# A change to a kernel

A Trainium2 kernel in raw Bass. Each change is traced through the code before it is run; then its result is given, and at the end why.

## The inputs

The reference program's inputs, by name, type and shape:

~~~text
L0_attn_hidden_states: float32 [2, 512, 512]
L0_attn_in_proj_w: float32 [18560, 512]
L0_attn_conv_w: float32 [10240, 1, 4]
L0_attn_conv_b: float32 [10240]
L0_attn_dt_bias: float32 [128]
L0_attn_A_log: float32 [128]
L0_attn_D: float32 [128]
L0_attn_norm_w: float32 [8192]
L0_attn_out_proj_w: float32 [512, 8192]
L0_ffn_base_W: float32 [512, 512]
L0_ffn_gate_W: float32 [28, 512]
L0_ffn_lora_A: float32 [28, 8, 512]
L0_ffn_lora_B: float32 [28, 512, 8]
~~~

## The kernel

This version passes the check below. Parts that the changes do not touch are left out, as marked.

~~~python
from contextlib import ExitStack
import concourse.bass as bass
from concourse import mybir
ALU = mybir.AluOpType
ACT = mybir.ActivationFunctionType
F32 = mybir.dt.float32
F32R = mybir.dt.float32r
BF16 = mybir.dt.bfloat16
U32 = mybir.dt.uint32
P = 128
BATCH = 2
SEQ = 512
HID = 512
HEADS = 128
HEAD_DIM = 64
GROUPS = 8
STATE = 128
# ... lines 18 to 24 left out
CHUNKS = SEQ // P
STEPS = 2 * CHUNKS
HALF_HEADS = HEADS // GROUPS // 2
HALF_CH = HALF_HEADS * HEAD_DIM
HT = HALF_CH // P
LORA = EXPERTS * RANK
ROUTED = 256
LT = 2
LP = LORA // LT
CUM_ROWS = 3
PAR = 50 + 5 * HT
TILE_STEPS = [[("x1", 2)], [("x1", 3)], [("b", 0)], [("c", 0), ("x0", 0)],
              [("x0", 1)], [("x0", 2), ("x0", 3)], [("x1", 0)], [("x1", 1)]]
LAST_TILE_STEPS = [[("x1", 2)], [("x1", 3)], [], [], [], [], [], []]
FIRST_TILES = [("b", 0), ("c", 0), ("x0", 0), ("x0", 1), ("x0", 2), ("x0", 3), ("x1", 0), ("x1", 1)]
PAR_OF = {("x1", t): 5 * t for t in range(4)} | {("b", 0): 20, ("c", 0): 25} | {
    ("x0", t): 30 + 5 * t for t in range(4)}
PAR_D, PAR_NORM = 50, 50 + 3 * HT
# ... lines 43 to 56 left out
RING = 3
RING_G = ring_order(False)
RING_LAST = ring_order(True)
HALF_0_TILES = FIRST_TILES.index(("x1", 0))
# ... lines 61 to 67 left out
CREDIT = 2
def layer_kernel(nc, x_in, w_xbc, w_dt, w_gate, w_out, w_base, w_routed, w_lora_b, params,
                 dt_bias, a_log, ident_in, tri_in, rows_rhs_in, rows_lhs_in, expert_ids, out):
    cum_dram = nc.dram_tensor("cum_rows", [HEADS, CUM_ROWS, SEQ], BF16, kind="Internal").ap()
    with ExitStack() as ctx:
        def sb(name, shape, dt=F32):
            return ctx.enter_context(nc.sbuf_tensor(name, shape, dt))
        def ps(name, shape):
            return ctx.enter_context(nc.psum_tensor(name, shape, F32))
        def sem(name):
            return ctx.enter_context(nc.semaphore(name))
        ident = sb("ident", [P, P])
        tri = sb("tri", [P, P])
        ones = sb("ones", [P, P])
        xn_hi = sb("xn_hi", [P, KT, SEQ], F32R)
        xn_lo = sb("xn_lo", [P, KT, SEQ], F32R)
        acc = sb("acc", [P, CHUNKS, HID])
        part = sb("part", [P, CHUNKS, HID])
# ... lines 86 to 95 stand in the diff
        tile_lo = sb("tile_lo", [P, 2, KT * P], F32R)
        load_raw = sb("load_raw", [P, 4, HID])
        wg_hi = sb("wg_hi", [P, KT, HALF_CH], F32R)
        wg_lo = sb("wg_lo", [P, KT, HALF_CH], F32R)
        wo_hi = sb("wo_hi", [P, HT, HID], F32R)
        wo_lo = sb("wo_lo", [P, HT, HID], F32R)
        par_next = sb("par_next", [P, PAR])
        par = sb("par", [P, PAR])
        conv = sb("conv", [P, 2, SEQ])
        conv_tanh = sb("conv_tanh", [P, 2, SEQ])
        rows_rhs = sb("rows_rhs", [P, 2, HALF_HEADS * P], BF16)
        rows_lhs = sb("rows_lhs", [P, 2, P], BF16)
        decay = sb("decay", [P, HALF_HEADS, P])
        mix = sb("mix", [P, HALF_HEADS, P])
        mix_hi = sb("mix_hi", [P, HALF_HEADS, P], BF16)
        mix_lo = sb("mix_lo", [P, HALF_HEADS, P], BF16)
# ... lines 112 to 125 stand in the diff
        y_sq = sb("y_sq", [P, HALF_CH])
        yt_hi = sb("yt_hi", [P, HT, P], F32R)
        yt_lo = sb("yt_lo", [P, HT, P], F32R)
        gate_tanh = sb("gate_tanh", [P, HALF_CH])
        gate = sb("gate", [P, 2, HALF_CH])
# ... lines 131 to 157 left out
        ring = ps("ring", [P, RING, 512])
        ps_diff = ps("ps_diff", [P, HALF_HEADS, P])
        ps_x = ps("ps_x", [P, 512])
        ps_y = ps("ps_y", [P, 512])
        ps_s = ps("ps_s", [P, 512])
        routed = ps_diff[:, :, :].rearrange("p (c a) i -> p c (a i)", a=ROUTED // P)
        hg = mix[:, :, :].rearrange("p h i -> p (h i)")[:, 0:CHUNKS * LORA].rearrange("p (c n) -> p c n", c=CHUNKS)
        hg_t = conv_tanh[0:LP, :, :].rearrange("p a (c t i) -> p (a c) t i", c=2, t=LT)
        fin = decay[:, :, :].rearrange("p (c a) i -> p c (a i)", c=2)
        consts_in, consts_done = sem("consts_in"), sem("consts_done")
        x_loaded, cum_stored = sem("x_loaded"), sem("cum_stored")
        par_in, par_done = sem("par_in"), sem("par_done")
        tile_in = [sem("tile_in0"), sem("tile_in1")]
        tile_hi_done, tile_lo_done = sem("tile_hi_done"), sem("tile_lo_done")
        load_in = sem("load_in")
        gate_hi_done, gate_lo_done = sem("gate_hi_done"), sem("gate_lo_done")
        wout_scaled, wout_hi_done = sem("wout_scaled"), sem("wout_hi_done")
        wout_lo_first, wout_lo_done = sem("wout_lo_first"), sem("wout_lo_done")
        rows_in = [sem("rows_in0"), sem("rows_in1")]
# ... lines 177 to 194 stand in the diff
        ln2_var, ln2_pow = sem("ln2_var"), sem("ln2_pow")
        turned, turned_hi, turned_lo = sem("turned"), sem("turned_hi"), sem("turned_lo")
        dve_link, a_exp = sem("dve_link"), sem("a_exp")
        dt_abs, dt_exp, dt_w, dt_ln, dt_a = (sem(n) for n in ("dt_abs", "dt_exp", "dt_w", "dt_ln", "dt_a"))
        dt_biased, dt_turned = sem("dt_biased"), sem("dt_turned")
        cum_ready, cum_exps, cum_sub, cum_split = sem("cum_ready"), sem("cum_exps"), sem("cum_sub"), sem("cum_split")
        acc_zeroed = sem("acc_zeroed")
        routed_ready, base_last = sem("routed_ready"), sem("base_last")
        top_done, prob_exp, hg_done, hg_turned, hgt_done = (
            sem(n) for n in ("top_done", "prob_exp", "hg_done", "hg_turned", "hgt_done"))
        res_in, fin_done, out_stored = sem("res_in"), sem("fin_done"), sem("out_stored")
        def done(b, g, s, back=0):
            return g * STEPS + (CREDIT + b * GROUPS * STEPS + s - back + 1)
        def carried(b, g, s):
            n = 2 * (CHUNKS - 1)
            return g * n + (b * GROUPS * n + (s // CHUNKS) * (CHUNKS - 1) + s % CHUNKS + 1)
# ... lines 211 to 215 left out
        def tile_no(b, g, s, i, last):
            steps = LAST_TILE_STEPS if last else TILE_STEPS
            return g * TILES_G + (b * TILES_B + TILES_PRO + sum(map(len, steps[:s])) + i)
# ... lines 219 to 221 left out
        def ring_no(b, g, key, last):
            local = (RING_LAST if last else RING_G)[key]
            return g * len(RING_G) + (b * RING_B + len(RING_PRO) + local)
        def ring_slot(b, key, last):
            return ring_no(b, GROUPS - 1 if last else 0, key, last) % RING
        def first_no(b, i):
            return b * TILES_B + 1 + i
        def ring_pro(b, key):
            return b * RING_B + RING_PRO[key]
        def ring_epi(b, key):
            return (b + 1) * RING_B - len(RING_EPI) + RING_EPI[key]
        def half_no(b, g, h):
            return g * 2 + (b * 2 * GROUPS + h + 1)
        def gate_no(b, g, h):
            return g * 2 + (b * (2 * GROUPS + 2) + h + 1)
        def load_no(b, g, k):
# ... lines 238 to 243 stand in the diff
            return g * STEPS + (b * GROUPS * STEPS + s + 1)
        def chunk(c):
            return slice(c * P, (c + 1) * P)
        def heads(g, s):
            return bass.ds(g * (2 * HALF_HEADS) + (s // CHUNKS) * HALF_HEADS, HALF_HEADS)
# ... lines 249 to 252 left out
        def f(ap):
            return ap.bitcast(F32)
# ... lines 255 to 261 left out
        def is_last(last, s):
            return last and s == STEPS - 1
# ... lines 264 to 269 left out
        def _(sp):
# ... lines 271 to 279 left out
            def load_rows(b, g, s):
                sp.wait_ge(diff_done, done(b, g, s, 2))
                hb = g * 2 + s // CHUNKS
                rows = cum_dram[bass.ds(hb * HALF_HEADS, HALF_HEADS)]
# ... lines 284 to 295 left out
            def load(src, split, value):
                sp.wait_ge(split, value)
                sp.dma_start(load_raw[:, :, :].rearrange("p a n -> p (a n)"), src).then_inc(load_in, 16)
# ... lines 299 to 302 left out
            def load_first(b):
                if b:
                    sp.wait_ge(par_done, par_no(b - 1, GROUPS - 1))
                sp.dma_start(par_next[:, :], params[0]).then_inc(par_in, 16)
                n = b * TILES_B
                if b:
                    sp.wait_ge(tile_lo_done, n - 1)
                sp.dma_start(tile_raw[:, n % 2, :], w_dt).then_inc(tile_in[n % 2], 16)
                n = first_no(b, 0)
                if b:
                    load_tile(b, FIRST_TILES[0], n, n % 2, 0)
                    load(w_gate[0], gate_lo_done, b * (2 * GROUPS + 2))
                else:
                    sp.dma_start(tile_raw[:, n % 2, :], w_xbc[2 * HT]).then_inc(tile_in[n % 2], 16)
                    sp.dma_start(load_raw[:, :, :].rearrange("p a n -> p (a n)"), w_gate[0]).then_inc(load_in, 16)
                load_tile(b, FIRST_TILES[1], n + 1, (n + 1) % 2, 0)
            load_first(0)
            for b in range(BATCH):
                for i in range(2, len(FIRST_TILES)):
                    n = first_no(b, i)
                    load_tile(b, FIRST_TILES[i], n, n % 2, group_of(FIRST_TILES[i], -1))
                    if i == 2:
                        load(w_out[0], gate_lo_done, gate_no(b, 0, 0))
                        sp.wait_ge(par_done, par_no(b, -1))
                        sp.dma_start(par_next[:, :], params[1]).then_inc(par_in, 16)
                sp.wait_ge(cum_split, b + 1)
                sp.dma_start(cum_dram, cum_parts[:, :, :]).then_inc(cum_stored, 16)
                sp.wait_ge(cum_stored, 16 * (b + 1))
                load_rows(b, 0, 0)
                n = tile_no(b, 0, 0, 0, False)
                load_tile(b, TILE_STEPS[0][0], n, n % 2, 0)
                def body(g, last):
                    for s in range(STEPS):
                        if not is_last(last, s):
# ... lines 337 to 340 left out
                        if s == 1:
                            sp.wait_ge(wout_lo_first, half_no(b, g, 0))
                            load(pick_half(w_gate, g, 1), wout_lo_done, half_no(b, g, 0))
                            if not last:
                                sp.wait_ge(par_done, par_no(b, g))
# ... lines 346 to 372 left out
        def _(pe):
            def product(dst, pairs_lhs, pairs_rhs, group=False):
                n = len(pairs_lhs)
                for k, ((lh, ll), (rh, rl)) in enumerate(zip(pairs_lhs, pairs_rhs)):
                    nc.tensor.matmul(dst, lh, rh, start=(k == 0), stop=False)
                    nc.tensor.matmul(dst, lh, rl, start=False, stop=False)
                    last = nc.tensor.matmul(dst, ll, rh, start=False, stop=(k == n - 1 and not group))
                return last
# ... lines 381 to 411 left out
            def turn_normed(i, c):
# ... lines 413 to 415 left out
                bank = (ps_x, ps_y)[i % 2]
# ... lines 417 to 419 left out
            for b in range(BATCH):
# ... lines 421 to 447 left out
                for c in range(CHUNKS):
                    if c == 0:
                        pe.wait_ge(conv_done, first_no(b, 1) - b)
                    r = ring_pro(b, ("bg", c))
                    bg_product(c, r, r % RING)
                def open_step(g, s):
                    h, c = (s // CHUNKS) % 2, s % CHUNKS
                    pe.wait_ge(rows_in[s % 2], g * (32 * STEPS // 2) + 32 * (b * GROUPS * STEPS // 2 + s // 2 + 1))
                    pe.wait_ge(decay_done, done(b, g, s, 1))
                    for q in range(2):
                        last = nc.tensor.matmul(ps_diff[:, 4 * q:4 * q + 4, :].rearrange("p h i -> p (h i)"),
                                                rows_lhs[:, s % 2, :], rows_rhs[:, s % 2, 512 * q:512 * (q + 1)],
                                                start=True, stop=True)
                    last.then_inc(diff_done, 1)
                    pe.wait_ge(xs_done, done(b, g, s, 1))
                    for t in range(HT):
                        last = nc.tensor.transpose(ps_x[:, chunk(t)], x_cm[:, h, t, chunk(c)], ident[:, :])
# ... lines 465 to 478 stand in the diff
                open_step(0, 0)
                for i in range(HALF_0_TILES, len(FIRST_TILES)):
                    first_tile(i)
                open_sum(0, 0)
                def body(g, last_group):
                    steps = LAST_TILE_STEPS if last_group else TILE_STEPS
# ... lines 485 to 497 stand in the diff
                            cols = slice(j * HEAD_DIM, (j + 1) * HEAD_DIM)
                            for m, xx in ((mix_hi, xs_hi), (mix_hi, xs_lo), (mix_lo, xs_hi)):
                                last = nc.tensor.matmul(ps_y[:, cols], m[:, j, :], xx[:, cols], start=False,
                                                        stop=(m is mix_lo), skip_group_check=True)
                        last.then_inc(ydiag_ready, 1)
                        if not is_last(last_group, s):
                            if s == CHUNKS - 1:
                                pe.wait_ge(conv_done, tile_no(b, g, 1, 0, last_group) - b)
                            if s == STEPS - 1:
                                pe.wait_ge(conv_done, tile_no(b, g, STEPS - 3, 1, False) - b)
# ... lines 508 to 512 left out
                            key = ("gate", s)
                            gate_product((c + 1) % CHUNKS, ring_no(b, g, key, last_group), ring_slot(b, key, last_group))
                        if s >= CHUNKS and not last_group:
                            if s == CHUNKS:
                                pe.wait_ge(conv_done, tile_no(b, g, 3, 0, False) - b)
                            key = ("bg", s)
# ... lines 519 to 523 left out
                        for i, tile in enumerate(steps[s]):
                            if i == 1:
                                carry(g, s + 1)
                            key = ("tile", s, i)
# ... lines 528 to 537 left out
                        key = ("out", s)
# ... lines 539 to 573 left out
        def _(act):
# ... lines 575 to 577 left out
            def hi_load(dst, value, tiles=range(KT), width=HID):
                act.wait_ge(load_in, value)
                for k in tiles:
                    src = load_raw[:, k, :] if width == HID else \
                        load_raw[:, 0:2, :].rearrange("p a n -> p (a n)")[:, k * width:(k + 1) * width]
                    nc.scalar.activation(dst[:, k, 0:width], src, ACT.Copy).then_inc(gate_hi_done, 1)
            def scale_wout(value, norm, tiles=range(HT)):
                act.wait_ge(load_in, value)
                for t in tiles:
                    nc.scalar.activation(load_raw[:, t, :], load_raw[:, t, :], ACT.Copy,
                                         scale=norm[:, t:t + 1]).then_inc(wout_scaled, 1)
            def hi_wout(n, q):
                act.wait_ge(wout_scaled, n * HT)
                nc.scalar.activation(wo_hi[:, 2 * q:2 * q + 2, :], load_raw[:, 2 * q:2 * q + 2, :],
                                     ACT.Copy).then_inc(wout_hi_done, 1)
            def scale_conv(tile, r, bank, buf):
                o = PAR_OF[tile]
                act.wait_ge(ring_full, r + 1)
                nc.scalar.activation(conv[:, buf, :], ring[:, bank, :], ACT.Identity,
                                     bias=par[:, o + 4:o + 5], scale=par[:, o + 3:o + 4]).then_inc(conv_scaled, 1)
            def tanh_conv(r, buf):
                act.wait_ge(ring_free, r + 1)
                nc.scalar.activation(conv_tanh[:, buf, :], conv[:, buf, :], ACT.Tanh).then_inc(conv_tanh_done, 1)
# ... lines 601 to 610 stand in the diff
                                     ACT.Copy).then_inc(turned_hi, 1)
            for q in (decay_done, xs_hi_done, mix_hi_done, sq_done, yt_hi_done):
                act.sem_inc(q, CREDIT)
            act.wait_ge(consts_in, 16 * 8)
            nc.scalar.activation(a_b[:, :], alog_b[:, :], ACT.Exp).then_inc(a_exp, 1)
            for b in range(BATCH):
                def first_tile(i):
# ... lines 618 to 620 left out
                    elif b:
                        act.wait_ge(conv_done, n - 2 - b + (i == 0))
                    hi_tile(n % 2, 16 * (n // 2 + 1))
                def first_scale(i):
                    n = first_no(b, i)
                    r = ring_pro(b, ("tile", i))
                    if n - 2 - b > 0:
                        act.wait_ge(conv_done, n - 2 - b)
# ... lines 629 to 658 left out
                nc.scalar.activation(chunk_dec[:, :, :].rearrange("p c h -> p (c h)"), ps_s[:, :],
                                     ACT.Exp).then_inc(cum_exps, 1)
                for i in range(3, HALF_0_TILES):
# ... lines 662 to 664 left out
                    if i == 4:
                        act.wait_ge(cum_sub, b + 1)
                        nc.scalar.activation(end_dec[:, :, :].rearrange("p c h -> p (c h)"), out_tmp[:, :],
                                             ACT.Exp).then_inc(cum_exps, 1)
                        r = ring_pro(b, ("gate",))
                        tanh_gate(r, r % RING)
                act.wait_ge(par_in, 16 * (b * (GROUPS + 1) + 2))
                scale_wout(load_no(b, 0, 0), par_next[:, PAR_NORM:])
# ... lines 673 to 685 stand in the diff
                    nc.scalar.activation(xs_hi[:, :], xs[:, :], ACT.Copy).then_inc(xs_hi_done, 1)
# ... lines 687 to 706 stand in the diff
                n = tile_no(b, 0, 0, 0, False)
                hi_tile(n % 2, 16 * (n // 2 + 1))
                def body(g, last):
# ... lines 710 to 724 stand in the diff
                            hi_xs(g, s + 1)
                            tanh_gate(ring_no(b, g, ("gate", s), last), ring_slot(b, ("gate", s), last))
                        act.wait_ge(y_turned, done(b, g, s))
                        nc.scalar.activation(yt_hi[:, :, :].rearrange("p t i -> p (t i)"), ps_y[:, :],
                                             ACT.Copy).then_inc(yt_hi_done, 1)
                        act.wait_ge(y_done, done(b, g, s))
                        act.wait_ge(sq_done, done(b, g, s, 1))
                        nc.scalar.activation(y_sq[:, :], y[:, :], ACT.Square, scale=GROUP_CH ** -0.5,
                                             accum_out=ssq[:, s:s + 1]).then_inc(sq_done, 1)
                        if c == CHUNKS - 2:
                            hi_load(wg_hi, load_no(b, g, 2 * h + 1), range(1))
                        if not is_last(last, s):
# ... lines 737 to 751 stand in the diff
                            if s == CHUNKS - 1:
                                scale_wout(load_no(b, g, 2), par[:, PAR_NORM + HT:], tiles)
                            if s == STEPS - 1:
# ... lines 755 to 762 left out
                act.wait_ge(ring_full, ring_no(b, GROUPS - 1, ("out", STEPS - 1), True) + 1)
# ... lines 764 to 767 left out
                nc.scalar.activation(prob[:, 0, :], prob[:, 2, :], ACT.Exp).then_inc(prob_exp, 1)
                for q, bank in enumerate((ps_y, ps_x)):
                    act.wait_ge(hg_turned, b * 2 + q + 1)
                    nc.scalar.activation(conv_tanh[0:LP, q, :], bank[0:LP, :], ACT.Copy).then_inc(hgt_done, 1)
        @block.gpsimd
        def _(pool):
# ... lines 774 to 779 left out
            def lo_tile(n, slot):
                pool.wait_ge(tile_hi_done, n + 1)
                nc.gpsimd.tensor_tensor(tile_lo[:, slot, :], tile_raw[:, slot, :], f(tile_hi[:, slot, :]),
                                        ALU.subtract).then_inc(tile_lo_done, 1)
            def lo_load(dst, hi, value, width=HID):
                for k in range(KT):
                    pool.wait_ge(gate_hi_done, value * KT - (KT - 1 - k))
                    src = load_raw[:, k, :] if width == HID else \
# ... lines 788 to 799 stand in the diff
            nc.gpsimd.memset(ones[:, :], 1.0).then_inc(consts_done, 1)
            pool.wait_ge(consts_done, 1)
            def open_sequence(b):
                power()
                for i in range(-1, 1):
                    lo_tile(first_no(b, i), first_no(b, i) % 2)
            open_sequence(0)
            for b in range(BATCH):
                nc.gpsimd.memset(acc[:, :, :], 0.0).then_inc(acc_zeroed, 1)
                lo_load(wg_lo, wg_hi, gate_no(b, 0, 0))
                for i in range(1, len(FIRST_TILES)):
# ... lines 811 to 816 stand in the diff
                                                ALU.mult).then_inc(xd_done, 1)
# ... lines 818 to 834 stand in the diff
                    steps = LAST_TILE_STEPS if last else TILE_STEPS
                    for s in range(STEPS):
                        h, c = divmod(s, CHUNKS)
                        c2 = (c + 1) % CHUNKS
                        pool.wait_ge(ysum_done, gate_step(b, g, s))
                        pool.wait_ge(sq_done, done(b, g, s, 1))
                        nc.gpsimd.tensor_tensor(y[:, :], y_sum[:, :], gate[:, s % 2, :],
# ... lines 842 to 860 stand in the diff
                                                        ALU.subtract).then_inc(wout_lo_done, 1)
                            if len(steps[s]) == 2:
                                lo_tile(tile_no(b, g, s, 1, last), tile_slot(b, s, 1, last))
                            make_xd(g, s + 1)
                            lo_xs(g, s + 1)
                        if s == CHUNKS - 2:
# ... lines 867 to 874 stand in the diff
                                                    ALU.pow).then_inc(rstd_done, 1)
# ... lines 876 to 881 stand in the diff
                run_groups(pool, body)
                lo_load(wg_lo, wg_hi, gate_no(b, GROUPS, 0))
# ... lines 884 to 893 left out
        def _(dve):
# ... lines 895 to 901 left out
            def layer_norm(src, ready=None, chunks=range(CHUNKS)):
                made = []
# ... lines 904 to 918 left out
            def lo_turned(i, c):
                dve.wait_ge(turned_hi, i + 1)
                nc.vector.tensor_tensor(xn_lo[:, :, chunk(c)], (ps_x, ps_y)[i % 2][:, :].rearrange("p (k t) -> p k t", k=KT),
                                        f(xn_hi[:, :, chunk(c)]), ALU.subtract).then_inc(turned_lo, 1)
# ... lines 923 to 933 left out
            def make_conv(tile, n, b, buf):
                dve.wait_ge(conv_tanh_done, n - b)
                nc.vector.scalar_tensor_tensor(out=cm_of(tile), in0=conv_tanh[:, buf, :], scalar=1.0,
                                               in1=conv[:, buf, :], op0=ALU.add, op1=ALU.mult).then_inc(conv_done, 1)
            def make_gate(slot, bank, value):
                dve.wait_ge(gate_tanh_done, value)
# ... lines 940 to 954 stand in the diff
            def take_out(c, half, r, bank, summed):
                dve.wait_ge(ring_full, r + 1)
                if half == 0:
                    nc.vector.tensor_copy(part[:, c, :], ring[:, bank, :]).then_inc(ring_free, 1)
# ... lines 959 to 961 left out
                nc.vector.tensor_tensor(out_tmp[:, :], ring[:, bank, :], part[:, c, :], ALU.add).then_inc(ring_free, 1)
            def sum_out(c, r, normed):
                dve.wait_ge(rstd_done, normed)
                dve.wait_ge(ring_free, r + 1)
                nc.vector.scalar_tensor_tensor(out=acc[:, c, :], in0=out_tmp[:, :], scalar=rstd[:, c:c + 1],
                                               in1=acc[:, c, :], op0=ALU.mult, op1=ALU.add).then_inc(acc_done, 1)
            for q in (mix_done, mix_lo_done, xs_done, yt_lo_done):
                dve.sem_inc(q, CREDIT)
            def open_sequence(b):
                dve.wait_ge(x_loaded, 16 * (b + 1))
                layer_norm(lambda c: part[:, c, :])
                for c in range(CHUNKS):
                    normed(x_cm[:, 1, c, :], part[:, c, :], c).then_inc(ln_out, 1)
# ... lines 975 to 978 left out
            open_sequence(0)
            close_input(0)
            dve.wait_ge(consts_in, 16 * 8)
            for slot in range(2):
                nc.vector.tensor_copy(rows_rhs[:, slot, :], decay[:, :, :].rearrange("p h i -> p (h i)"))
                nc.vector.tensor_copy(rows_lhs[:, slot, :], mix[:, 0, :])
            for b in range(BATCH):
                def first_tap(i):
                    n, r = first_no(b, i), ring_pro(b, ("tile", i))
                    tap_conv(FIRST_TILES[i], n, b, r % RING, n % 2)
                def first_conv(i):
                    make_conv(FIRST_TILES[i], first_no(b, i), b, first_no(b, i) % 2)
                dve.wait_ge(dt_biased, b + 1)
                dve.sem_inc(ring_free, 1)
                dve.wait_ge(dt_exp, b + 1)
                nc.vector.tensor_scalar(out_tmp[:, :], y_sq[:, :], 1.0, None, ALU.add).then_inc(dt_w, 1)
# ... lines 995 to 1032 left out
                for c in range(CHUNKS):
                    r = ring_pro(b, ("bg", c))
                    make_bg(c, r % RING, bg_no(b, 0, c))
                def make_xs(g, s):
                    dve.wait_ge(x_turned, done(b, g, s))
                    nc.vector.tensor_tensor(by_head(xs[:, :]), by_head(ps_x[:, :]),
                                            over_dim(dt_all[:, s % CHUNKS, heads(g, s)]), ALU.mult).then_inc(xs_done, 1)
# ... lines 1040 to 1048 stand in the diff
                                            ALU.subtract).then_inc(mix_lo_done, 1)
                make_xs(0, 0)
                make_mix(0, 0)
                first_tap(HALF_0_TILES)
# ... lines 1053 to 1057 left out
                def open_step(g, s):
                    if s % CHUNKS < CHUNKS - 1:
                        dve.wait_ge(ds_ready, carried(b, g, s))
                        if s % CHUNKS == 0:
                            nc.vector.tensor_copy(state[:, :], ps_s[:, :]).then_inc(state_done, 1)
                        else:
                            dve.wait_ge(state_decayed, decayed(b, g, s))
                            nc.vector.tensor_tensor(state[:, :], ps_s[:, :], state_dec[:, :],
                                                    ALU.add).then_inc(state_done, 1)
                    dve.wait_ge(ydiag_ready, done(b, g, s))
                    if s % CHUNKS > 0:
                        dve.wait_ge(yoff_done, received(b, g, s))
                        nc.vector.tensor_tensor(y_sum[:, :], ps_y[:, :], y_off[:, :], ALU.add).then_inc(ysum_done, 1)
                    else:
                        nc.vector.tensor_copy(y_sum[:, :], ps_y[:, :]).then_inc(ysum_done, 1)
# ... lines 1073 to 1079 stand in the diff
                open_step(0, 0)
                def body(g, last):
                    steps = LAST_TILE_STEPS if last else TILE_STEPS
                    for s in range(STEPS):
# ... lines 1084 to 1088 left out
                        if c == 0:
                            dve.wait_ge(wout_hi_done, 2 * half_no(b, g, h) - 1)
                            nc.vector.tensor_tensor(wo_lo[:, 0:2, :], load_raw[:, 0:2, :], f(wo_hi[:, 0:2, :]),
                                                    ALU.subtract).then_inc(wout_lo_first, 1)
# ... lines 1093 to 1096 left out
                        dve.wait_ge(yt_hi_done, done(b, g, s))
# ... lines 1098 to 1186 left out
def kernel(L0_attn_hidden_states, L0_attn_in_proj_w, L0_attn_conv_w, L0_attn_conv_b, L0_attn_dt_bias,
# ... lines 1188 to 1223 left out
    rows_rhs = np.zeros((P, HALF_HEADS * P), np.float32)
# ... lines 1225 to 1227 left out
    rows_lhs = np.zeros((P, P), np.float32)
# ... lines 1229 to 1257 left out
~~~

## The check

Each version is built for the chip and then run in the instruction-level simulator with its race detector on. The run must end, and the outputs must be finite and agree with the reference within bounds. A version can fail by a data race, a semaphore race, a deadlock, NaN or inf, wrong values, a read of memory that it has not written, or a refusal by the build. The simulator fills memory that was never written with NaN and refuses most reads of bytes that still belong to an earlier tile.

## Change 1, to the kernel above

~~~diff
--- before.py
+++ after.py
@@ -86,10 +86,8 @@
         x_cm = sb("x_cm", [P, 2, HT, SEQ])
         b_cm = sb("b_cm", [P, SEQ])
         c_cm = sb("c_cm", [P, SEQ])
-        c_hi = sb("c_hi", [P, CHUNKS, P], F32R)
-        c_lo = sb("c_lo", [P, CHUNKS, P], F32R)
-        bt_hi = sb("bt_hi", [P, CHUNKS, STATE], F32R)
-        bt_lo = sb("bt_lo", [P, CHUNKS, STATE], F32R)
+        c_keep = sb("c_keep", [P, CHUNKS, P])
+        bt = sb("bt", [P, CHUNKS, STATE])
         gram = sb("gram", [P, CHUNKS, P])
         tile_raw = sb("tile_raw", [P, 2, KT * P])
         tile_hi = sb("tile_hi", [P, 2, KT * P], F32R)
@@ -112,14 +110,10 @@
         xs = sb("xs", [P, HALF_CH])
         xs_hi = sb("xs_hi", [P, HALF_CH], BF16)
         xs_lo = sb("xs_lo", [P, HALF_CH], BF16)
-        dx = sb("dx", [P, HT, P])
+        dx = sb("dx", [P, 2, HT, SEQ])
         xd = sb("xd", [P, HALF_CH])
-        xd_hi = sb("xd_hi", [P, HALF_CH], F32R)
-        xd_lo = sb("xd_lo", [P, HALF_CH], F32R)
         state = sb("state", [P, HALF_CH])
         state_dec = sb("state_dec", [P, HALF_CH])
-        st_hi = sb("st_hi", [P, HALF_CH], F32R)
-        st_lo = sb("st_lo", [P, HALF_CH], F32R)
         y_off = sb("y_off", [P, HALF_CH])
         y_sum = sb("y_sum", [P, HALF_CH])
         y = sb("y", [P, HALF_CH])
@@ -177,18 +171,18 @@
         ring_full, ring_free = sem("ring_full"), sem("ring_free")
         conv_scaled = sem("conv_scaled")
         conv_tapped, conv_tanh_done, conv_done = sem("conv_tapped"), sem("conv_tanh_done"), sem("conv_done")
-        diff_done, diff_abs, decay_done = sem("diff_done"), sem("diff_abs"), sem("decay_done")
+        diff_done, decay_done = sem("diff_done"), sem("decay_done")
         mix_done, mix_hi_done, mix_lo_done = sem("mix_done"), sem("mix_hi_done"), sem("mix_lo_done")
         x_turned, xs_done, xs_hi_done, xs_lo_done = sem("x_turned"), sem("xs_done"), sem("xs_hi_done"), sem("xs_lo_done")
         dx_done = sem("dx_done")
-        xd_done, xd_hi_done, xd_lo_done = sem("xd_done"), sem("xd_hi_done"), sem("xd_lo_done")
+        xd_done = sem("xd_done")
         yoff_ready, yoff_done = sem("yoff_ready"), sem("yoff_done")
-        ds_ready, state_done, st_hi_done, st_lo_done = sem("ds_ready"), sem("state_done"), sem("st_hi_done"), sem("st_lo_done")
+        ds_ready, state_done = sem("ds_ready"), sem("state_done")
         state_decayed = sem("state_decayed")
         ydiag_ready, ysum_done, y_done, sq_done = sem("ydiag_ready"), sem("ysum_done"), sem("y_done"), sem("sq_done")
         y_turned, yt_hi_done, yt_lo_done = sem("y_turned"), sem("yt_hi_done"), sem("yt_lo_done")
         gate_tanh_done = sem("gate_tanh_done")
-        bg_hi_done, bg_lo_done = sem("bg_hi_done"), sem("bg_lo_done")
+        bg_kept, gram_done = sem("bg_kept"), sem("gram_done")
         var_done, rstd_done = sem("var_done"), sem("rstd_done")
         acc_done = sem("acc_done")
         ln_var, ln_pow, ln_out = sem("ln_var"), sem("ln_pow"), sem("ln_out")
@@ -238,6 +232,8 @@
             return g * (16 * 4) + 16 * (b * LOADS_B + 1 + k + 1)
         def par_no(b, g):
             return g + (b * (GROUPS + 1) + 2)
+        def dx_no(b, g, k):
+            return g * (2 * HT) + (b * 2 * HT * GROUPS + HT + k)
         def bg_no(b, g, c):
             return g * CHUNKS + (b * GROUPS * CHUNKS + c + 1)
         def gate_step(b, g, s):
@@ -465,14 +461,18 @@
                     last.then_inc(x_turned, 1)
                 def carry(g, s):
                     if s % CHUNKS > 0:
-                        pe.wait_ge(st_lo_done, carried(b, g, s - 1))
-                        product(ps_s[:, :], [(c_hi[:, s % CHUNKS, :], c_lo[:, s % CHUNKS, :])],
-                                [(st_hi[:, :], st_lo[:, :])]).then_inc(yoff_ready, 1)
+                        pe.wait_ge(state_done, carried(b, g, s - 1))
+                        nc.tensor.matmul(ps_s[:, :], c_keep[:, s % CHUNKS, :], state[:, :],
+                                         start=True, stop=True).then_inc(yoff_ready, 1)
                 def open_sum(g, s):
-                    pe.wait_ge(dx_done, done(b, g, s))
+                    h, c = (s // CHUNKS) % 2, s % CHUNKS
+                    if s == CHUNKS:
+                        pe.wait_ge(dx_done, dx_no(b, g, HT))
+                    if s in (0, STEPS):
+                        pe.wait_ge(dx_done, dx_no(b, g, 2 * HT if s else 0))
                     pe.wait_ge(yt_lo_done, done(b, g, s, 1))
                     for t in range(HT):
-                        nc.tensor.matmul(ps_y[:, chunk(t)], dx[:, t, :], ident[:, :], is_transpose=True,
+                        nc.tensor.matmul(ps_y[:, chunk(t)], dx[:, h, t, chunk(c)], ident[:, :], is_transpose=True,
                                          start=(t == 0), stop=False, skip_group_check=True)
                 pe.wait_ge(conv_done, first_no(b, HALF_0_TILES - 1) - b)
                 pe.wait_ge(cum_split, b + 1)
@@ -485,13 +485,13 @@
                     for s in range(STEPS):
                         h, c = divmod(s, CHUNKS)
                         if s == 0:
-                            pe.wait_ge(bg_lo_done, bg_no(b, g, CHUNKS - 1))
+                            pe.wait_ge(bg_kept, bg_no(b, g, CHUNKS - 1))
                         if c < CHUNKS - 1:
                             if c > 0:
                                 pe.wait_ge(yoff_done, received(b, g, s))
-                            pe.wait_ge(xd_lo_done, carried(b, g, s))
-                            product(ps_s[:, :], [(bt_hi[:, c, :], bt_lo[:, c, :])],
-                                    [(xd_hi[:, :], xd_lo[:, :])]).then_inc(ds_ready, 1)
+                            pe.wait_ge(xd_done, carried(b, g, s))
+                            nc.tensor.matmul(ps_s[:, :], bt[:, c, :], xd[:, :],
+                                             start=True, stop=True).then_inc(ds_ready, 1)
                         pe.wait_ge(mix_lo_done, done(b, g, s))
                         pe.wait_ge(xs_lo_done, done(b, g, s))
                         for j in range(HALF_HEADS):
@@ -601,10 +601,15 @@
             def tanh_gate(r, bank):
                 act.wait_ge(ring_full, r + 1)
                 nc.scalar.activation(gate_tanh[:, :], ring[:, bank, :], ACT.Tanh, scale=0.5).then_inc(gate_tanh_done, 1)
-            def hi_bg(c, r, bank):
+            def keep_bg(c, r, bank):
                 act.wait_ge(ring_full, r + 1)
-                nc.scalar.activation(bt_hi[:, c, :], ring[:, bank, 0:P], ACT.Copy)
-                nc.scalar.activation(c_hi[:, c, :], c_cm[:, chunk(c)], ACT.Copy).then_inc(bg_hi_done, 1)
+                nc.scalar.activation(bt[:, c, :], ring[:, bank, 0:P], ACT.Copy)
+                nc.scalar.activation(c_keep[:, c, :], c_cm[:, chunk(c)], ACT.Copy).then_inc(bg_kept, 1)
+            def make_dx(h, t, made, which):
+                act.wait_ge(conv_done, made)
+                o = PAR_D + which * HT + t
+                nc.scalar.activation(dx[:, h, t, :], x_cm[:, h, t, :], ACT.Copy,
+                                     scale=par[:, o:o + 1]).then_inc(dx_done, 1)
             def hi_turned(i, c):
                 act.wait_ge(turned, i + 1)
                 nc.scalar.activation(xn_hi[:, :, chunk(c)], (ps_x, ps_y)[i % 2][:, :].rearrange("p (k t) -> p k t", k=KT),
@@ -673,13 +678,11 @@
                 first_tanh(HALF_0_TILES - 1)
                 for c in range(CHUNKS):
                     r = ring_pro(b, ("bg", c))
-                    hi_bg(c, r, r % RING)
-                def split_decay(g, s):
+                    keep_bg(c, r, r % RING)
+                def make_decay(g, s):
                     act.wait_ge(diff_done, done(b, g, s))
                     act.wait_ge(mix_done, done(b, g, s, 1))
-                    nc.scalar.activation(decay[:, :, :], ps_diff[:, :, :], ACT.Abs).then_inc(diff_abs, 1)
-                    act.wait_ge(diff_abs, gate_step(b, g, s))
-                    nc.scalar.activation(decay[:, :, :], decay[:, :, :], ACT.Exp, scale=-1.0).then_inc(decay_done, 1)
+                    nc.scalar.activation(decay[:, :, :], ps_diff[:, :, :], ACT.Exp).then_inc(decay_done, 1)
                 def hi_xs(g, s):
                     act.wait_ge(xs_done, done(b, g, s))
                     act.wait_ge(ydiag_ready, done(b, g, s, 1))
@@ -687,20 +690,31 @@
                 def hi_mix(g, s):
                     act.wait_ge(mix_done, done(b, g, s))
                     nc.scalar.activation(mix_hi[:, :, :], mix[:, :, :], ACT.Copy).then_inc(mix_hi_done, 1)
-                def hi_xd(g, s):
-                    if s % CHUNKS < CHUNKS - 1:
-                        act.wait_ge(xd_done, carried(b, g, s))
-                        nc.scalar.activation(xd_hi[:, :], xd[:, :], ACT.Copy).then_inc(xd_hi_done, 1)
                 def hi_next(g, s, last):
                     for i in range(len(next_tiles(s, last))):
                         slot = tile_slot(b, s + 1, i, last)
                         n0 = tile_no(b, 0, s + 1, i, last)
                         hi_tile(slot, g * (16 * TILES_G // 2) + 16 * (n0 // 2 + 1))
-                split_decay(0, 0)
+                for t in range(HT):
+                    make_dx(0, t, first_no(b, FIRST_TILES.index(("x0", t))) - b, 2)
+                def ready_dx(g, s, last):
+                    if s == 0:
+                        return [(1, 0, first_no(b, HALF_0_TILES) - b if isinstance(g, int) and g == 0 else
+                                 tile_no(b, g - 1, 6, 0, False) - b, 1)]
+                    if s == 1:
+                        return [(1, 1, tile_no(b, g - 1, 7, 0, False) - b, 1),
+                                (1, 2, tile_no(b, g, 0, 0, last) - b, 1)]
+                    if s == 2:
+                        return [(1, 3, tile_no(b, g, 1, 0, last) - b, 1)]
+                    if last or s < CHUNKS:
+                        return []
+                    return {4: [(0, 0, tile_no(b, g, 3, 1, last) - b, 2)], 5: [(0, 1, tile_no(b, g, 4, 0, last) - b, 2)],
+                            6: [(0, 2, tile_no(b, g, 5, 0, last) - b, 2), (0, 3, tile_no(b, g, 5, 1, last) - b, 2)],
+                            7: []}[s]
+                make_decay(0, 0)
                 hi_xs(0, 0)
                 first_scale(HALF_0_TILES)
                 hi_mix(0, 0)
-                hi_xd(0, 0)
                 first_scale(HALF_0_TILES + 1)
                 first_tanh(HALF_0_TILES)
                 first_tanh(HALF_0_TILES + 1)
@@ -710,15 +724,12 @@
                     steps = LAST_TILE_STEPS if last else TILE_STEPS
                     for s in range(STEPS):
                         h, c = divmod(s, CHUNKS)
-                        if c < CHUNKS - 1:
-                            act.wait_ge(state_done, carried(b, g, s))
-                            nc.scalar.activation(st_hi[:, :], state[:, :], ACT.Copy).then_inc(st_hi_done, 1)
                         if c == 0:
                             act.wait_ge(ring_full, ring_no(b, g, ("gate", 0), last) if s == 0 else
                                         ring_no(b, g, ("out", s - 1), last) + 1)
                             hi_wout(half_no(b, g, h), 0)
                         if not is_last(last, s):
-                            split_decay(g, s + 1)
+                            make_decay(g, s + 1)
                         if c == 0:
                             hi_wout(half_no(b, g, h), 1)
                         if not is_last(last, s):
@@ -737,15 +748,15 @@
                             hi_mix(g, s + 1)
                         if s >= CHUNKS and not last:
                             key = ("bg", s)
-                            hi_bg(c, ring_no(b, g, key, last), ring_slot(b, key, last))
+                            keep_bg(c, ring_no(b, g, key, last), ring_slot(b, key, last))
                         if c == CHUNKS - 2:
                             hi_load(wg_hi, load_no(b, g, 2 * h + 1), range(1, KT))
-                        if not is_last(last, s):
-                            hi_xd(g, s + 1)
+                        if s == 0:
+                            act.wait_ge(par_done, par_no(b, g))
+                        for h_dx, t, made, which in ready_dx(g, s, last):
+                            make_dx(h_dx, t, made, which)
                         for i, tile in enumerate(steps[s]):
                             key = ("tile", s, i)
-                            if s == 0:
-                                act.wait_ge(par_done, par_no(b, g))
                             act.wait_ge(conv_done, tile_no(b, g, s, i, last) - (2 + b))
                             scale_conv(tile, ring_no(b, g, key, last), ring_slot(b, key, last), tile_slot(b, s, i, last))
                             tiles = range(i * HT // len(steps[s]), (i + 1) * HT // len(steps[s]))
@@ -788,12 +799,6 @@
                         load_raw[:, 0:2, :].rearrange("p a n -> p (a n)")[:, k * width:(k + 1) * width]
                     last = nc.gpsimd.tensor_tensor(dst[:, k, 0:width], src, f(hi[:, k, 0:width]), ALU.subtract)
                 last.then_inc(gate_lo_done, 1)
-            def make_dx(which, h, c):
-                o = PAR_D + which * HT
-                nc.gpsimd.tensor_tensor(dx[:, :, :], x_cm[:, h, :, chunk(c)],
-                                        par[:, o:o + HT].unsqueeze(2).to_broadcast([P, HT, P]),
-                                        ALU.mult).then_inc(dx_done, 1)
-            pool.sem_inc(dx_done, CREDIT)
             pool.sem_inc(xs_lo_done, CREDIT)
             pool.sem_inc(y_done, CREDIT)
             nc.gpsimd.memset(minus_half[:, :], -0.5)
@@ -811,6 +816,8 @@
                     lo_tile(first_no(b, i), first_no(b, i) % 2)
                 def make_xd(g, s):
                     if s % CHUNKS < CHUNKS - 1:
+                        if s > 0:
+                            pool.wait_ge(ds_ready, carried(b, g, s - 1 - (s == CHUNKS or s == STEPS)))
                         pool.wait_ge(xs_done, done(b, g, s))
                         nc.gpsimd.tensor_tensor(by_head(xd[:, :]), by_head(xs[:, :]),
                                                 over_dim(end_dec[:, s % CHUNKS, heads(g, s)]),
@@ -818,17 +825,9 @@
                 def lo_xs(g, s):
                     pool.wait_ge(xs_hi_done, done(b, g, s))
                     nc.gpsimd.tensor_tensor(xs_lo[:, :], xs[:, :], xs_hi[:, :], ALU.subtract).then_inc(xs_lo_done, 1)
-                def lo_xd(g, s):
-                    if s % CHUNKS < CHUNKS - 1:
-                        pool.wait_ge(xd_hi_done, carried(b, g, s))
-                        nc.gpsimd.tensor_tensor(xd_lo[:, :], xd[:, :], f(xd_hi[:, :]),
-                                                ALU.subtract).then_inc(xd_lo_done, 1)
-                pool.wait_ge(conv_done, first_no(b, HALF_0_TILES - 1) - b)
-                make_dx(0, 0, 0)
                 pool.wait_ge(cum_exps, 2 * b + 2)
                 make_xd(0, 0)
                 lo_xs(0, 0)
-                lo_xd(0, 0)
                 n = tile_no(b, 0, 0, 0, False)
                 lo_tile(n, n % 2)
                 def body(g, last):
@@ -842,19 +841,7 @@
                                                 ALU.mult).then_inc(y_done, 1)
                         if steps[s] and c > 0:
                             lo_tile(tile_no(b, g, s, 0, last), tile_slot(b, s, 0, last))
-                        if c < CHUNKS - 1:
-                            pool.wait_ge(st_hi_done, carried(b, g, s))
-                            nc.gpsimd.tensor_tensor(st_lo[:, :], state[:, :], f(st_hi[:, :]),
-                                                    ALU.subtract).then_inc(st_lo_done, 1)
                         if not is_last(last, s):
-                            if s == 0:
-                                pool.wait_ge(par_done, par_no(b, g))
-                            if s == CHUNKS - 1:
-                                pool.wait_ge(conv_done, tile_no(b, g, 1, 0, last) - b)
-                            if s == STEPS - 1:
-                                pool.wait_ge(conv_done, tile_no(b, g, STEPS - 3, 1, False) - b)
-                            pool.wait_ge(ydiag_ready, done(b, g, s))
-                            make_dx((s + 1) // CHUNKS, ((s + 1) // CHUNKS) % 2, c2)
                             if c == 0:
                                 pool.wait_ge(wout_hi_done, 2 * half_no(b, g, h))
                                 nc.gpsimd.tensor_tensor(wo_lo[:, 2:4, :], load_raw[:, 2:4, :], f(wo_hi[:, 2:4, :]),
@@ -867,8 +854,6 @@
                             lo_load(wg_lo, wg_hi, gate_no(b, g, 1))
                         if s == STEPS - 2 and not last:
                             lo_load(wg_lo, wg_hi, gate_no(b, g + 1, 0))
-                        if not is_last(last, s):
-                            lo_xd(g, s + 1)
                         if h == 1:
                             pool.wait_ge(var_done, bg_no(b, g, c))
                             nc.gpsimd.tensor_tensor(rstd[:, c:c + 1], var[:, c:c + 1], minus_half[:, :],
@@ -876,6 +861,7 @@
                         if c == CHUNKS - 1 and next_tiles(s, last):
                             lo_tile(tile_no(b, g, s + 1, 0, last), tile_slot(b, s + 1, 0, last))
                         if c2 in (1, 2):
+                            pool.wait_ge(state_done, carried(b, g, s))
                             nc.gpsimd.tensor_tensor(by_head(state_dec[:, :]), by_head(state[:, :]),
                                                     over_dim(chunk_dec[:, c2, heads(g, s + 1)]),
                                                     ALU.mult).then_inc(state_decayed, 1)
@@ -940,15 +926,12 @@
                 nc.vector.scalar_tensor_tensor(out=gate[:, slot, :], in0=gate_tanh[:, :], scalar=1.0,
                                                in1=ring[:, bank, :], op0=ALU.add, op1=ALU.mult).then_inc(ring_free, 1)
             def make_bg(c, bank, value):
-                dve.wait_ge(bg_hi_done, value)
-                nc.vector.tensor_tensor(bt_lo[:, c, :], ring[:, bank, 0:P], f(bt_hi[:, c, :]), ALU.subtract)
+                dve.wait_ge(bg_kept, value)
                 nc.vector.tensor_tensor(gram[:, c, :], ring[:, bank, P:2 * P], tri[:, :], ALU.mult).then_inc(ring_free, 1)
-                nc.vector.tensor_tensor(c_lo[:, c, :], c_cm[:, chunk(c)], f(c_hi[:, c, :]),
-                                        ALU.subtract).then_inc(bg_lo_done, 1)
             def take_params(b, g):
                 dve.wait_ge(par_in, g * 16 + 16 * (b * (GROUPS + 1) + 2))
                 if not isinstance(g, int) or g >= 0:
-                    dve.wait_ge(dx_done, done(b, g, 0))
+                    dve.wait_ge(dx_done, dx_no(b, g, 0))
                 nc.vector.tensor_scalar(par[:, 0:PAR_D], par_next[:, 0:PAR_D], 0.5, None, ALU.mult)
                 nc.vector.tensor_copy(par[:, PAR_D:PAR], par_next[:, PAR_D:PAR]).then_inc(par_done, 1)
                 dve.wait_ge(par_done, par_no(b, g))
@@ -1040,9 +1023,9 @@
                 def make_mix(g, s):
                     c = s % CHUNKS
                     dve.wait_ge(decay_done, done(b, g, s))
-                    nc.vector.tensor_tensor(mix[:, :, :], decay[:, :, :],
-                                            gram[:, c:c + 1, :].to_broadcast([P, HALF_HEADS, P]),
-                                            ALU.mult).then_inc(mix_done, 1)
+                    nc.vector.scalar_tensor_tensor(out=mix[:, :, :], in0=decay[:, :, :], scalar=1.0,
+                                                   in1=gram[:, c:c + 1, :].to_broadcast([P, HALF_HEADS, P]),
+                                                   op0=ALU.min, op1=ALU.mult).then_inc(mix_done, 1)
                 def lo_mix(g, s):
                     dve.wait_ge(mix_hi_done, done(b, g, s))
                     nc.vector.tensor_tensor(mix_lo[:, :, :], mix[:, :, :], mix_hi[:, :, :],
@@ -1073,7 +1056,7 @@
                 def close_step(g, s, last):
                     for i, tile in enumerate((LAST_TILE_STEPS if last else TILE_STEPS)[s]):
                         if tile == ("x1", 0):
-                            dve.wait_ge(dx_done, done(b, g, STEPS - 1))
+                            dve.wait_ge(dx_done, dx_no(b, g, HT))
                         make_conv(tile, tile_no(b, g, s, i, last), b, tile_slot(b, s, i, last))
                     take_out(s % CHUNKS, s // CHUNKS, ring_no(b, g, ("out", s), last), ring_slot(b, ("out", s), last),
                              bg_no(b, g, s % CHUNKS) - 1)
~~~

### Trace

1. The hunks, in order.
- SBUF: `c_hi/c_lo`, `bt_hi/bt_lo`, `xd_hi/xd_lo` and `st_hi/st_lo` go. `c_keep` and `bt` (fp32) arrive, and `dx` grows to [P, 2, HT, SEQ].
- Semaphores: `diff_abs`, `xd_hi/lo_done`, `st_hi/lo_done` and `bg_hi/lo_done` go; `bg_kept` and `gram_done` arrive. `dx_no` is added.
- PE: `carry`, `open_sum` and the ds matmul change operands and waits.
- ACT: `keep_bg`, `make_dx`, `ready_dx` and `make_decay` (one Exp); `hi_xd` and the state copy go.
- Pool: `make_dx`, `lo_xd`, the state split and the `ydiag_ready`/`conv_done`/`par_done` waits go. Waits on `ds_ready` and `state_done` are added.
- DVE: `make_bg` loses two subtractions, `take_params` and `close_step` wait on `dx_no`, and `make_mix` clamps with `ALU.min`.

2. Space. HALF_HEADS = 8, HALF_CH = 512, HT = 4. `dx` goes from 2 to 16 KiB. The splits free 2 + 2 + 4 + 4 = 12 KiB. Net growth is 2 KiB per partition; lines 131 to 157 are left out, so no total can be formed.

3. Operands. `nc.tensor.matmul(ps_s[:, :], c_keep[:, s % CHUNKS, :], state[:, :]` is fp32 by fp32, 128x128 by 128x512, with one 2 KiB bank as output. That keeps the one-bank limit in the Trainium skill's PSUM page. `make_dx` is an ACT Copy with a [P,1] scale, SBUF to SBUF, the form `scale_wout` already has. `make_mix` has three SBUF operands from partition 0.

4. Counts of `dx_done`. The prologue gives 4, then a full group gives 1 at s=0, 2 at s=1, 1 at s=2, 1 at s=4, 1 at s=5 and 2 at s=6, which is 8. The last group gives 4. One sequence totals 4 + 7*8 + 4 = 64, equal to `b * 2 * HT * GROUPS`. `dx_no(0,0,0)` = 4 is the prologue, `dx_no(0,0,HT)` = 8 is half 1, and 12 is half 0 of group 1. `open_sum(g, 8)` has h = 0, c = 0 and waits for 12 in group 0. Only ACT increments, and the old Pool credit is removed with its waits.

5. Does each `make_dx` wait for the right tile? The pro tiles are 1 to 8. For g = 0, s = 0 the wait is first_no(0,6) = 7, which is (x1,0). For s = 1, tile_no(0,-1,7,0) = -10 + 9 + 9 = 8 is (x1,1), and tile 9 is (x1,2). For s = 2, tile 10 is (x1,3). At s = 4 the prefix is 1+1+1 = 3 plus i = 1, which is (x0,0). At s = 5, step 4 is (x0,1), and s = 6 takes both tiles of step 5. A middle group g = 3, s = 0 uses 20 + 9 + 8 = 37, the (x1,0) made in step 6 of group 2. The last group shares the sums for steps 0 and 1. `conv_done` equals n - b after tile n, so each value names its own tile.

6. Which D column? The old call used which 0 and 1 for the halves of g and 2 for half 0 of g+1, all in par(g). The body keeps 1 and 2. The prologue moves from 0 to 2 in the par of g = -1, which by the same convention is group 0, half 0. The host fill of `params` is left out, so this rests on the convention.

7. Can `par` be overwritten under a reader? `take_params` waits `dx_no(b, g, 0)`, after all dx made from par(g-1). The ACT reads at s = 0 come after `act.wait_ge(par_done, par_no(b, g))`. Could that DVE wait precede what ACT needs in the prologue? `first_tap(HALF_0_TILES)`, printed after `make_mix(0, 0)`, still works on a prologue tile with the old parameters, so the take for group 0 comes later than `make_bg`. ACT reaches its four prologue copies without it.

8. Overwrites of `x_cm`. (x1,0) is rewritten at step 6 after `dve.wait_ge(dx_done, dx_no(b, g, HT))`, and ACT made those by s = 2. (x0,t) is rewritten from step 3, after the parameter take has covered half 0. `dx[:, 1]` is rewritten at s = 0 after `y_turned` of that step; PE had finished `open_sum(g-1, 7)` long before. `dx[:, 0]` is rewritten from s = 4, after its last read, issued in step 2.

9. Could ACT's conv wait close a cycle? At step s, `hi_mix(g, s + 1)` comes earlier and already waits for a DVE mix made in step s. The DVE body between is left out, but conversions of step s-1 need tanhs that ACT issued in step s-1, and (x1,0) also the `dx` copies that ACT made by s = 2. No printed line makes them need ACT's later work.

10. `state`. PE now reads it directly. `carry(g, s+1)` waits state_done(s), and the next ds matmul comes later on PE. In the steps, DVE rewrites `state` only after that matmul's ds_ready. The TensorE page of the Trainium skill states that matmuls complete in program order, so that increment covers the carry read. The same state_done also shows that DVE has left `ps_s`. Pool reads `state` after `pool.wait_ge(state_done, carried(b, g, s))`, and DVE waits `state_decayed` before the next sum. The rewrite of `state_dec` at c=1 waits state_done of the step that read the old one.

11. `xd`. `make_xd` for s=1 waits carried 1, s=2 waits 2, s=4 waits carried(2) = 3, and s=8 waits carried(6) = 3+2+1 = 6. Each is the last ds product that read `xd`. PE issues ds(s) at the top of step s with `xd` already made, so no cycle forms. For b = 1 the s=0 call follows Pool's wait on ysum_done of the last step, behind PE's ydiag.

12. Removed Pool waits. `lo_xs` overwrites `xs_lo`, which PE reads. It waits xs_hi_done(s+1), and `hi_xs` waits `ydiag_ready` with back 1, so the order survives. `ps_y` is guarded by `yt_lo_done`. `wo_lo[2:4]` waits `wout_hi_done`, behind the previous out product's `ring_full`.

13. `bt`, `c_keep`, `gram`. ACT rewrites bt[c] at step 4+c after `ring_full` of a product that PE issues behind its ds read. `c_keep` was read by the carry a step earlier. PE waits `bg_kept` at s=0 for all four; the second ACT copy's increment follows the first on a FIFO engine. DVE reads the ring bank after `bg_kept`, so ACT and DVE do not meet there. `gram_done` has no waiter. In the prologue gram[0] frees the slot that the fourth bg product needs, and `keep_bg(3)` precedes `make_decay`, so decay_done orders the gram write before the mix.

14. Decay. Exp(-|d|) becomes Exp(d) clamped at 1. Where d is negative on kept entries the value is equal. On masked entries d is positive and exp may reach inf; min(inf, 1) = 1, times the zero of `tri` gives 0, so no NaN reaches `mix`. Two points stay open: the sign of d, set in left-out row lines, and whether d passes about 88 and an intermediate inf in `decay` counts as a failure. Input magnitudes are not printed.

15. Weighing. No printed line gives a certain fault. The riskiest new access is PE's read of `state`, closed by ds_ready coming after it on PE; the next is `dx` against `par`, closed by `dx_no(b, g, 0)`. The remaining danger is an inf on the way in `decay`, then the sign of d. The forecast is a pass.

Verdict before the run: it passes the check (chance of passing: 70 in 100).

### Result

The version produced NaN or inf.

~~~text
NonfiniteError: dt.float32@ps_diff_set:[[1024, 128], [1, 1024]]_acted has 1622 nonfinite elements, 1.23748779296875%
~~~

## Trying a fix

Step 14 found it: the message's `ps_diff_set` activation, 128 by 1024, is `make_decay`'s bare `ACT.Exp`, whose 1622 nonfinite elements precede the `ALU.min` clamp. The exponent must be bounded before Exp. ACT's former Abs pass and `diff_abs` do so without new cross-engine work.

~~~diff
--- before.py
+++ after.py
@@ -172,5 +172,5 @@
         conv_scaled = sem("conv_scaled")
         conv_tapped, conv_tanh_done, conv_done = sem("conv_tapped"), sem("conv_tanh_done"), sem("conv_done")
-        diff_done, decay_done = sem("diff_done"), sem("decay_done")
+        diff_done, diff_abs, decay_done = sem("diff_done"), sem("diff_abs"), sem("decay_done")
         mix_done, mix_hi_done, mix_lo_done = sem("mix_done"), sem("mix_hi_done"), sem("mix_lo_done")
         x_turned, xs_done, xs_hi_done, xs_lo_done = sem("x_turned"), sem("xs_done"), sem("xs_hi_done"), sem("xs_lo_done")
@@ -683,5 +683,7 @@
                     act.wait_ge(diff_done, done(b, g, s))
                     act.wait_ge(mix_done, done(b, g, s, 1))
-                    nc.scalar.activation(decay[:, :, :], ps_diff[:, :, :], ACT.Exp).then_inc(decay_done, 1)
+                    nc.scalar.activation(decay[:, :, :], ps_diff[:, :, :], ACT.Abs).then_inc(diff_abs, 1)
+                    act.wait_ge(diff_abs, gate_step(b, g, s))
+                    nc.scalar.activation(decay[:, :, :], decay[:, :, :], ACT.Exp, scale=-1.0).then_inc(decay_done, 1)
                 def hi_xs(g, s):
                     act.wait_ge(xs_done, done(b, g, s))
~~~

Exp now receives `-|d|`, so `decay` stays between 0 and 1 for either sign of finite d, and the clamp in `make_mix` changes nothing. `diff_abs` rises once per step and matches `gate_step`; its wait adds no dependency on another engine. No SBUF is added and one semaphore returns. The remaining risk is a fault in the unprinted lines that the early stop hid, chiefly an ordering of `dx`, `xd` or `state`, which the trace found closed. Chance of passing: 85 in 100.

The patched version passed the check.

The run confirms that the `ACT.Abs` pass before Exp removes the nonfinite values; the patched version was not run on a chip. The nonfinite values are gone rather than hidden from the check; the run does not show that a chip needs this. It gives up the change's single Exp pass and its dropped `diff_abs`. With `decay` at most 1, the `ALU.min` in `make_mix` now has nothing to clamp and could go back to the plain multiply. The run that passed tested the other hunks together, not one by one.

## Why change 1 failed

The check's own list names "NaN or inf" beside wrong values, so each Exp result has to be finite, also where `tri` discards it later. Before the change, `ACT.Abs` with `scale=-1.0` kept Exp's argument at or below zero for either sign.

On a chip, likely only the checker objects (not run). By the code, `min` turns inf into 1 and `tri` multiplies it by 0.

The trace in hindsight. Step 14 reached the fault and left it open, and step 15 still forecast a pass.

The check says that the outputs must be finite, and its list of failures separately includes "NaN or inf", without limiting it to the outputs. That should have weighed heavily on the open question. The removed `ACT.Abs` was the only printed bound on Exp's argument, and the new `ALU.min` on the next engine shows that values above 1 were expected. Differences run over up to 127 steps, so an average of about 0.7 a step passes 88.7. Step 14 asked for magnitudes where this low threshold should have moved the odds.

Step 14 also took min(inf, 1) = 1 as given; the patched version no longer depends on it, nor on the sign of d. The recounts of steps 2, 4, 5 and 11 agree with the code: 2 KiB net growth, 64 `dx_done` increments per sequence, tile 37, and carried values 1, 2, 3 and 6.

To carry over. When a change drops an abs, clamp or mask ahead of an Exp and bounds the result only afterwards, check the Exp's own output on the entries discarded later: a check that forbids inf on the way fails there even if the final product is finite.
